# A change to a kernel

A Trainium2 kernel in raw Bass. Each change is traced through the code before it is run; then its result is given, and at the end why.

## The inputs

From the reference program:

~~~python
kernel_name = 'mk_adj_resnorm_d2_adj_r2_100cc3'
~~~

The reference program's inputs, by name, type and shape:

~~~text
x: float32 [8, 1024, 64]
adj: float32 [1024, 1024]
L0_gnn_weight: float32 [320, 64]
L0_gnn_bias: float32 [64]
L1_gnn_Wh: float32 [8, 64, 128]
L1_gnn_bh: float32 [8, 128]
L1_gnn_W_out: float32 [1024, 64]
L1_gnn_b_out: float32 [64]
~~~

## The kernel

This version passes the check below. Parts that the changes do not touch are left out, as marked.

~~~python
from contextlib import ExitStack
import concourse.bass as bass
from concourse import mybir
P = 128
ALU = mybir.AluOpType
ACT = mybir.ActivationFunctionType
F32 = mybir.dt.float32
F32R = mybir.dt.float32r
I32 = mybir.dt.int32
AX_X = mybir.AxisListType.X
NEG_INF = -1e16
NEVER = 1e30
LOWEST = -3e38
SLOPE = 0.01
EPS = 1e-5
BANK = 512
class Job:
    def __init__(self, pair, odd, shift=0):
        n = odd + shift
        self.pair = pair + n // 2
        self.odd = n % 2
        self.at = (pair, odd)
    def back(self, n):
        return Job(self.at[0], self.at[1], -n)
    def count(self, each, plus=0):
        return self.pair * (2 * each) + (self.odd * each + plus)
def wait(eng, sem, value):
    if isinstance(value, int) and value <= 0:
        return
    eng.wait_ge(sem, value)
def program(nc, x, adj, w0, b0, wh, bh, wout, bout, out):
    B, N, C = x.shape
    H, _, D = wh.shape
    NT = N // P
    HT = NT // 2
    JOBS1 = B * H
    JOBS = JOBS1 + B
    assert 2 * C == P and D == P and N == 2 * BANK and H % 2 == 0 and B % 2 == 0
    with ExitStack() as ctx:
        def sb(name, shape, dt=F32, to=ctx):
            return to.enter_context(nc.sbuf_tensor(name, shape, dt))
        def sem(name):
            return ctx.enter_context(nc.semaphore(name))
        x1_dram = nc.dram_tensor("x1_scratch", [B, P, NT * C], F32, kind="Internal").ap()
        graph = sb("graph", [P, NT, N])
        x_hi = sb("x_hi", [P, B, N], F32R)
        x_lo = sb("x_lo", [P, B, N], F32R)
        m_table = sb("m_table", [P, H, P], F32R)
        ident = sb("ident", [P, P])
        dup = sb("dup", [P, C])
        sel = sb("sel", [P, 2, P])
        head_bias = sb("head_bias", [P, H, 2])
        out_bias = sb("out_bias", [P, C])
        general = sb("general", [P, 1], I32)
        prologue(nc, ctx, sem, locals())
        attention(nc, ctx, sem, locals())
def prologue(nc, ctx, sem, env):
    x, adj, w0, b0, wh, bh, bout = (env[k] for k in ("x", "adj", "w0", "b0", "wh", "bh", "bout"))
    B, N, C, H, NT = (env[k] for k in ("B", "N", "C", "H", "NT"))
    graph, x_hi, x_lo, m_table, ident, dup, sel, head_bias, out_bias, general, x1_dram = (
        env[k] for k in ("graph", "x_hi", "x_lo", "m_table", "ident", "dup", "sel", "head_bias", "out_bias",
                         "general", "x1_dram"))
    BC = B * C
    NP = B // 2
    assert B == NT and B == H
    with ExitStack() as tmp:
        def sb(name, shape, dt=F32):
            return tmp.enter_context(nc.sbuf_tensor(name, shape, dt))
        bank = tmp.enter_context(nc.psum_tensor("pro_psum", [P, 8, BANK], F32))
# ... lines 70 to 79 left out
        rows = sb("rows", [P, 5, 2 * BC])
# ... lines 81 to 88 left out
        w_t = x1[:, 0]
# ... lines 90 to 125 left out
        s_m = sem("p_m")
        s_mhi = sem("p_m_high")
        s_mlo = sem("p_m_low")
        s_bad = sem("p_bad")
        s_badt = sem("p_bad_turned")
        s_setup = sem("p_setup_dve")
        block = tmp.enter_context(nc.Block())
        def adj_banks(t):
            return bank[:, 2 * (t % 2):2 * (t % 2) + 2, :].rearrange("p a (j n) -> p (a j) n", n=P)
        def x1_banks(t):
            return bank[:, 4 + 2 * (t % 2):6 + 2 * (t % 2), :].rearrange("p a (b n) -> p (a b) n", n=P)
        def u_banks(t):
            return bank[:, 4 * (t % 2):4 * (t % 2) + 4, 0:4 * C].rearrange("p b (k n) -> p b k n", k=2)
        m_banks = bank[:, 6:8, :].rearrange("p a (h n) -> p (a h) n", n=P)
        @block.sync
        def _(sp):
            for t in range(NT):
                sp.dma_start(graph[:, t, :], adj[t * P:(t + 1) * P, :]).then_inc(s_adj[t], 16)
            for t in range(NT):
                sp.wait_ge(s_x1, t + 1)
                sp.dma_start(x1_dram.rearrange("b p (t c) -> p t b c", c=C)[:, t], x1[:, t % 2, :, 0]
                             ).then_inc(s_st[t % 2], 16)
            for k in range(2):
                sp.wait_ge(s_st[k], 16 * (NT // 2))
        @block.scalar
        def _(act):
            for k in range(2):
                act.dma_start(wk[k * C:(k + 1) * C], w0.rearrange("(k c) o -> c k o", c=C)).then_inc(s_wk, 16)
            for b in range(B):
                act.dma_start(x0[:, :, b * C:(b + 1) * C],
                              x[b].rearrange("(t p) c -> p t c", p=P)).then_inc(s_x[b // 2], 16)
            act.dma_start(bias0[:], b0.rearrange("(a c) -> a c", a=1).broadcast_to([P, C])).then_inc(s_w, 16)
            act.dma_start(out_bias[:], bout.rearrange("(a c) -> a c", a=1).broadcast_to([P, C])).then_inc(s_w, 16)
            act.dma_start(w_rows, wh.rearrange("h c d -> c h d")).then_inc(s_w, 16)
            act.dma_start(bias_rows[:], bh).then_inc(s_w, 16)
            for b in range(NP):
                for t in range(2 * b, 2 * b + 2):
                    act.wait_ge(s_tr, t + 1)
                    nc.scalar.activation(adj_hi[:, :, t * P:(t + 1) * P], adj_banks(t), ACT.Copy).then_inc(s_ahi, 1)
                act.wait_ge(s_xtr, b + 1)
                nc.scalar.activation(xt[:, b], bank[:, 4 + 2 * (b % 2):6 + 2 * (b % 2), :].rearrange("p a n -> p (a n)"),
                                     ACT.Copy).then_inc(s_xtc, 1)
            for t in range(NT):
                act.wait_ge(s_u, t + 1)
                nc.scalar.activation(u_hi[:, t].rearrange("p (b n) -> p b n", b=NP), u_banks(t)[:, :, 1],
                                     ACT.Copy).then_inc(s_uc, 1)
            for t in range(NT):
                act.wait_ge(s_av, t + 1)
                nc.scalar.activation(v_hi[:, t], bank[:, t % 2, :], ACT.Copy).then_inc(s_vhi, 1)
            act.wait_ge(s_wtr, 1)
            for k in range(2):
                nc.scalar.activation(w_t[:, :, k, :], bank[:, 4, :].rearrange("p (h c) -> p h c", h=H),
                                     ACT.Copy).then_inc(s_wtc, 1)
            for k, factor in enumerate((1.0, -SLOPE)):
                nc.scalar.activation(head_bias[:, :, k], bank[:, 5, 0:H], ACT.Copy, scale=factor)
            act.wait_ge(s_m, 1)
            nc.scalar.activation(m_table[:], m_banks, ACT.Copy).then_inc(s_mhi, 1)
            def high_part(t):
                act.wait_ge(s_t1, t + 1)
                nc.scalar.activation(x_hi[:, :, t * P:(t + 1) * P], x1_banks(t), ACT.Copy).then_inc(s_hi, 1)
            for t in range(NT):
                if t >= 2:
                    high_part(t - 2)
                act.wait_ge(s_cen, t + 1)
                nc.scalar.activation(sq[:, t % 2], cen[:, t % 2], ACT.Square).then_inc(s_sq, 1)
            high_part(NT - 2)
            high_part(NT - 1)
        @block.gpsimd
        def _(pool):
            nc.gpsimd.memset(ident[:], 0.0)
            nc.gpsimd.memset(wbd[:], 0.0)
            nc.gpsimd.memset(sel[:], 0.0)
            nc.gpsimd.memset(half[:], -0.5).then_inc(s_blank, 1)
            pool.wait_ge(s_blank, 1)
            nc.gpsimd.affine_select(out=ident[:], in_=ident[:], compare_op=ALU.not_equal, fill=1.0, base=0,
                                    pattern=[[-1, P]], channel_multiplier=1).then_inc(s_id, 1)
            pool.wait_ge(s_w, 64)
            for t in range(NT):
                pool.wait_ge(s_ud, t + 1)
                nc.gpsimd.tensor_tensor(x0[:, t].rearrange("p (b c) -> p b c", b=B),
                                        x0[:, t].rearrange("p (b c) -> p b c", b=B),
                                        bias0[:].rearrange("p (a c) -> p a c", a=1).broadcast_to([P, B, C]),
                                        ALU.add).then_inc(s_own, 1)
            for t in range(NT):
                pool.wait_ge(s_sum, t + 1)
                nc.gpsimd.tensor_scalar(stat[:, t % 2, 1], stat[:, t % 2, 0], -1.0 / C, 0.0,
                                        ALU.mult, ALU.add).then_inc(s_lp, 1)
                pool.wait_ge(s_ssq, t + 1)
                nc.gpsimd.tensor_scalar(stat[:, t % 2, 3], stat[:, t % 2, 2], 1.0 / C, EPS,
                                        ALU.mult, ALU.add).then_inc(s_lp, 1)
                pool.wait_ge(s_lp, 3 * t + 2)
                nc.gpsimd.tensor_tensor(stat[:, t % 2, 3], stat[:, t % 2, 3], half[:], ALU.pow).then_inc(s_lp, 1)
        @block.vector
        def _(dve):
# ... lines 220 to 276 left out
            def low_part(t):
                dve.wait_ge(s_hi, t + 1)
                nc.vector.tensor_tensor(x_lo[:, :, t * P:(t + 1) * P], x1_banks(t),
                                        x_hi[:, :, t * P:(t + 1) * P].bitcast(F32), ALU.subtract).then_inc(s_lo, 1)
            residual(0)
            for t in range(NT):
# ... lines 283 to 290 left out
                    low_part(t - 2)
                if t == 0:
                    dve.wait_ge(s_mhi, 1)
                    nc.vector.tensor_tensor(m_table[C:P], m_banks[C:P], m_table[C:P].bitcast(F32),
                                            ALU.subtract).then_inc(s_mlo, 1)
                    dve.wait_ge(s_badt, 1)
                    nc.vector.tensor_reduce(badrow[:], bank[0:1, 2, 0:P], AX_X, ALU.max).then_inc(s_bad, 1)
                    dve.wait_ge(s_bad, 2 * NT + 6)
                    nc.vector.tensor_copy(general[0:1, :], badrow[:]).then_inc(s_bad, 1)
                dve.wait_ge(s_sq, t + 1)
                nc.vector.reduce_sum(stat[:, k, 2], sq[:, k], AX_X).then_inc(s_ssq, 1)
# ... lines 302 to 314 left out
        def _(pe):
# ... lines 316 to 373 left out
            for t in range(NT):
# ... lines 375 to 377 left out
                if t == 0:
                    pe.wait_ge(s_wtc, 2)
                    for h in range(H):
                        wt = w_t[:, h].rearrange("p k c -> p (k c)")
                        last = nc.tensor.matmul(m_banks[:, h, :], wt, wt, start=True, stop=True)
                    last.then_inc(s_m, 1)
                    pe.wait_ge(s_bad, 2 * NT + 5)
                    nc.tensor.transpose(bank[0:1, 2, 0:P], bad[:, 3:4], ident[:]).then_inc(s_badt, 1)
                if t >= 2:
                    turn_x1(t - 2)
            turn_x1(NT - 2)
            turn_x1(NT - 1)
def attention(nc, ctx, sem, env):
    wh, wout, out = (env[k] for k in ("wh", "wout", "out"))
    B, N, C, H, D, NT, HT, JOBS1, JOBS = (env[k] for k in ("B", "N", "C", "H", "D", "NT", "HT", "JOBS1", "JOBS"))
    graph, x_hi, x_lo, m_table, ident, dup, sel, head_bias, out_bias, general, x1_dram = (
        env[k] for k in ("graph", "x_hi", "x_lo", "m_table", "ident", "dup", "sel", "head_bias", "out_bias",
                         "general", "x1_dram"))
    def sb(name, shape, dt=F32):
        return ctx.enter_context(nc.sbuf_tensor(name, shape, dt))
    def ps(name, shape):
        return ctx.enter_context(nc.psum_tensor(name, shape, F32))
    scores = ps("scores", [P, 2, N])
    turned = ps("turned", [P, NT, P])
    mixed = ps("mixed", [P, BANK])
    small = ps("small", [P, BANK])
    gated = sb("gated", [P, 2, N])
    prob = sb("prob", [P, 4, N])
    prob_t = sb("prob_t", [P, 2, NT, BANK])
    y_parts = sb("y_parts", [P, 2, N], F32R)
    x_rows = sb("x_rows", [P, 2, NT * C])
    m_now = sb("m_now", [P, 2, P], F32R)
    bias_now = sb("bias_now", [P, 2, 2])
    w_now = sb("w_now", [P, 2, D])
    wout_now = sb("wout_now", [P, 2, C])
    recip_b = sb("recip_b", [P, 2, BANK])
    mixed_n = sb("mixed_n", [P, 2, BANK])
    head_neg = sb("head_neg", [P, 2, BANK])
    head_act = sb("head_act", [P, 2, BANK])
    h_acc = sb("h_acc", [P, B, BANK])
    y_raw = sb("y_raw", [P, BANK])
    row_max = sb("row_max", [P, NT])
    neg_max = sb("neg_max", [P, NT])
    mask_at = sb("mask_at", [P, NT])
    row_sum = sb("row_sum", [P, 2, NT])
    recip = sb("recip", [P, 2, NT])
    fin, fin2 = (head_neg[:, k].rearrange("p (t c) -> p t c", c=C) for k in range(2))
    x1_b, y_out = (head_act[:, k].rearrange("p (t c) -> p t c", c=C) for k in range(2))
    h_now = m_table[:, 0:BANK // P].rearrange("p h n -> p (h n)").bitcast(F32)
    stat = sb("fstat", [P, 4, NT])
    idle = sb("idle", [P, NT])
    consts = sb("consts", [P, 5, NT])
    s_scores = sem("scores_ready")
    s_gated = sem("gated_ready")
    s_shift = sem("shift_ready")
# ... lines 433 to 440 left out
    s_norm = sem("mixed_n_ready")
    s_post = sem("post_product_ready")
    s_raw = sem("head_split_ready")
    s_act = sem("head_act_ready")
    s_out1 = sem("wout_product_ready")
    s_acc = sem("h_acc_ready")
    s_zero = sem("h_acc_zeroed")
    s_y = sem("y_product_ready")
    s_yhi = sem("y_high_ready")
    s_ylo = sem("y_low_ready")
    s_hsp = sem("h_parts_spread")
    s_hrow = sem("h_rows_product_ready")
    s_hrc = sem("h_rows_ready")
    s_fin = sem("fin_ready")
    s_fd = sem("final_steps_dve")
    s_fs = sem("final_sums")
    s_fp = sem("final_steps_pool")
    s_m = [sem(f"m_loaded{k}") for k in range(2)]
    s_xr = [sem(f"x_rows_loaded{k}") for k in range(2)]
    s_wl = [sem(f"w_loaded{k}") for k in range(2)]
    s_x1 = sem("x1_b_loaded")
# ... lines 462 to 464 left out
    def kind(n):
        return 0 if n < 0 or n >= JOBS else 1 if n < JOBS1 else 2
    def run(eng, body):
        def one(n):
            body(Job(n // 2, n % 2), kind(n + 1), kind(n), kind(n - 1), kind(n - 2))
        for n in range(2):
            one(n)
        with eng.Fori(1, JOBS1 // 2 - 1) as pair:
            for odd in range(2):
                body(Job(pair, odd), 1, 1, 1, 1)
        for n in range(JOBS1 - 2, JOBS1 + 2):
            one(n)
        with eng.Fori(JOBS1 // 2 + 1, JOBS // 2 - 1) as pair:
            for odd in range(2):
                body(Job(pair, odd), 2, 2, 2, 2)
        for n in range(JOBS - 2, JOBS + 2):
            one(n)
    def batch(job, k):
        return job.pair // (H // 2) if k == 1 else (job.pair - JOBS1 // 2) * 2 + job.odd
    def head(job):
        return (job.pair % (H // 2)) * 2 + job.odd
    recip_dram = nc.dram_tensor("recip_scratch", [2, N], F32, kind="Internal").ap()
    block = ctx.enter_context(nc.Block())
    @block.sync
    def _(sp):
        def load_m(job):
            wait(sp, s_y, job.count(2, -2))
            sp.dma_start(m_now[:, job.odd].bitcast(F32), m_table[:, head(job)].bitcast(F32)).then_inc(s_m[job.odd], 16)
        def load_rows(job):
            wait(sp, s_mixed, job.count(2, -2))
            sp.dma_start(x_rows[:, job.odd], x1_dram[batch(job, 1)]).then_inc(s_xr[job.odd], 16)
        def load_weights(job):
            wait(sp, s_out1, job.count(1, -1))
            sp.dma_start(bias_now[:, job.odd], head_bias[:, head(job)]).then_inc(s_wl[job.odd], 16)
            for k in range(2):
                sp.dma_start(w_now[k * C:(k + 1) * C, job.odd], wh[head(job)]).then_inc(s_wl[job.odd], 16)
            sp.dma_start(wout_now[:, job.odd], wout.rearrange("(h d) c -> h d c", h=H)[head(job)]
                         ).then_inc(s_wl[job.odd], 16)
        def spread_recip(job, a):
            row = recip_dram[job.odd, a * BANK:(a + 1) * BANK]
            sp.wait_ge(s_recip, job.count(2, a + 1))
            with nc.allow_non_contiguous_dma(reason="512 numbers"):
                sp.dma_start(row.rearrange("(t p) -> p t", p=P), recip[:, job.odd, a * HT:(a + 1) * HT]
                             ).then_inc(s_rst, 16)
            sp.wait_ge(s_rst, job.count(32, 16 * a + 16))
            sp.dma_start(recip_b[:, a], row.rearrange("(k n) -> k n", k=1).broadcast_to([P, BANK])
                         ).then_inc(s_rbc[a], 16)
        def body(job, nxt, now, bef, bef2):
            if now == 1 and not (isinstance(job.pair, int) and job.pair == JOBS1 // 2 - 1):
                load_m(job.back(-2))
            if now == 1:
                load_rows(job)
            if bef:
                spread_recip(job.back(1), 1)
            if now == 1:
                load_weights(job)
            if now:
                spread_recip(job, 0)
            if bef2 == 2:
                j2 = job.back(2)
                b = batch(j2, 2)
                sp.wait_ge(s_fd, j2.count(5, 5 - 5 * JOBS1))
                sp.dma_start(out[b].rearrange("(t p) c -> p t c", p=P), y_out).then_inc(s_store, 16)
            if bef == 2:
                j1 = job.back(1)
                if isinstance(j1.pair, int) and j1.pair == JOBS1 // 2 and j1.odd == 0:
                    sp.wait_ge(s_out1, JOBS1)
                wait(sp, s_fd, j1.count(5, 0 - 5 * JOBS1))
                sp.dma_start(x1_b.rearrange("p t c -> p (t c)"), x1_dram[batch(j1, 2)]).then_inc(s_x1, 16)
        for n in range(2):
            load_m(Job(0, n))
        run(sp, body)
        sp.wait_ge(s_store, 16 * B)
    @block.tensor
    def _(pe):
        def y_product(job, k, a):
            cols = slice(a * BANK, (a + 1) * BANK)
            b = batch(job, k)
            if k == 1:
                if a == 0:
                    pe.wait_ge(s_m[job.odd], job.pair * 16 + 16)
                nc.tensor.matmul(small[:], m_now[:, job.odd], x_hi[:, b, cols], start=True, stop=False)
                nc.tensor.matmul(small[:], m_now[:, job.odd], x_lo[:, b, cols],
                                 start=False, stop=True).then_inc(s_y, 1)
            else:
                pe.wait_ge(s_acc, b * H + H)
                nc.tensor.matmul(small[:], sel[:, a], h_acc[:, b], start=True, stop=True).then_inc(s_y, 1)
        def post_product(job, k, a):
            pe.wait_ge(s_norm, job.count(2, a + 1))
            if k == 1:
                pe.wait_ge(s_wl[job.odd], job.pair * 64 + 64)
                nc.tensor.matmul(small[:], w_now[:, job.odd], mixed_n[:, a], start=True,
                                 stop=True).then_inc(s_post, 1)
            else:
                for i in range(HT):
                    last = nc.tensor.matmul(small[:, i * C:(i + 1) * C], mixed_n[:, a, i * P:(i + 1) * P],
                                            dup[:], start=True, stop=True)
                last.then_inc(s_post, 1)
        def post_free(job, k, a):
            if k == 1:
                wait(pe, s_raw, job.count(2, a + 1))
            elif k == 2:
                pe.wait_ge(s_fin, job.count(2, a + 1 - 2 * JOBS1))
        def body(job, nxt, now, bef, bef2):
            j1, j2, jn = job.back(1), job.back(2), job.back(-1)
            def mix(t):
                a, pair = t // HT, t % HT
                if pair == 0:
                    pe.wait_ge(s_prob_t, j1.count(NT, a * HT + HT))
                    wait(pe, s_norm, j1.count(2, a))
                if t == 0:
                    if bef == 1:
                        pe.wait_ge(s_xr[j1.odd], j1.pair * 16 + 16)
                    else:
                        pe.wait_ge(s_hrc, j1.count(1, 1 - JOBS1))
                for e in range(2):
                    m = 2 * pair + e
                    last = nc.tensor.matmul(mixed[e * C:(e + 1) * C, :], x_rows[:, j1.odd, m * C:(m + 1) * C],
                                            prob_t[:, a, m, :], start=(pair == 0), stop=(pair == HT - 1))
                if pair == HT - 1:
                    last.then_inc(s_mixed, 1)
            for t in range(NT):
                if bef and t % HT == HT - 1:
                    mix(t)
                if now:
                    wait(pe, s_gated, job.count(NT, t - 1))
                    if t == 0:
                        pe.wait_ge(s_ylo, job.count(2, 2))
                        if now == 2:
                            pe.wait_ge(s_hsp, job.count(4, 4 - 4 * JOBS1))
                    b = batch(job, now)
                    for a in range(2):
                        cols = slice(a * BANK, (a + 1) * BANK)
# ... lines 598 to 618 left out
                if t == 3 and now == 2:
                    if bef2 == 1:
                        pe.wait_ge(s_acc, j2.count(1, 1))
                    else:
                        post_free(j2, bef2, 1)
                    for i in range(HT):
                        last = nc.tensor.transpose(small[:, i * P:(i + 1) * P], h_now[:, i * P:(i + 1) * P], ident[:])
                    last.then_inc(s_hrow, 1)
                if t in (5, 6) and nxt:
                    if t == 5 and bef2 == 1:
                        pe.wait_ge(s_acc, j2.count(1, 1))
                    if t == 5 and now == 2:
                        pe.wait_ge(s_hrc, job.count(1, 1 - JOBS1))
                    wait(pe, s_yhi, jn.count(2, t - 5))
                    y_product(jn, nxt, t - 5)
                if t == 7 and bef:
                    if nxt:
                        pe.wait_ge(s_yhi, jn.count(2, 2))
                    else:
                        post_free(j2, bef2, 1)
                        if now == 2:
                            pe.wait_ge(s_hrc, job.count(1, 1 - JOBS1))
                    post_product(j1, bef, 0)
                if bef and t % HT == 0:
                    mix(t)
        y_product(Job(0, 0), 1, 0)
        pe.wait_ge(s_yhi, 1)
        y_product(Job(0, 0), 1, 1)
        run(pe, body)
    @block.scalar
    def _(act):
        def y_high(job, k, a):
            cols = slice(a * BANK, (a + 1) * BANK)
            act.wait_ge(s_y, job.count(2, a + 1))
            if k == 2:
                wait(act, s_hrow, job.count(1, -JOBS1))
                rows = slice(a * C, (a + 1) * C)
                nc.scalar.activation(h_now[rows, :], small[rows, :], ACT.Copy)
            nc.scalar.activation(y_parts[:, job.odd, cols], small[:], ACT.Copy)
            wait(act, s_ylo, job.count(2, a))
            nc.scalar.activation(y_raw[:], small[:], ACT.Copy).then_inc(s_yhi, 1)
        def head_out(job, a):
            act.wait_ge(s_post, job.count(2, a + 1))
            wait(act, s_out1, job.count(1, 0))
            nc.scalar.activation(head_act[:, a], small[:], ACT.Relu, bias=bias_now[:, job.odd, 0:1], scale=1.0)
            nc.scalar.activation(head_neg[:, a], small[:], ACT.Relu, bias=bias_now[:, job.odd, 1:2],
                                 scale=-SLOPE).then_inc(s_raw, 1)
        def body(job, nxt, now, bef, bef2):
            j1, j2, jn = job.back(1), job.back(2), job.back(-1)
            for t in range(NT):
                if (t >= 1 and now) or (t < 1 and bef):
                    act.wait_ge(s_shift, job.count(NT, t))
                    wait(act, s_turned, job.count(NT, t - 4))
                    k = (t - 1) % NT
                    nc.scalar.activation(prob[:, k % 4], gated[:, k % 2], ACT.Exp, bias=neg_max[:, k:k + 1],
                                         scale=1.0).then_inc(s_exp, 1)
                if (t >= 3 and now) or (t < 3 and bef):
                    k = (t - 3) % NT
                    act.wait_ge(s_turned, job.count(NT, t - 2))
                    if k % HT == 0:
                        wait(act, s_mixed, (job if t >= 3 else j1).count(2, k // HT - 1))
                    nc.scalar.activation(prob_t[:, k // HT, :, (k % HT) * P:(k % HT + 1) * P], turned[:],
                                         ACT.Copy).then_inc(s_prob_t, 1)
                if t == 1 and bef2 == 1:
                    head_out(j2, 1)
                if t == 3 and now == 2:
                    act.wait_ge(s_hrow, job.count(1, 1 - JOBS1))
                    act.wait_ge(s_mixed, job.count(2, -2))
                    nc.scalar.activation(x_rows[:, job.odd].rearrange("p (a i c) -> p i a c", a=2, c=C),
                                         small[:].rearrange("p (i a c) -> p i a c", a=2, c=C),
                                         ACT.Copy).then_inc(s_hrc, 1)
                if t in (5, 6) and nxt:
                    y_high(jn, nxt, t - 5)
                if t == 7 and bef == 1:
                    head_out(j1, 0)
        for a in range(2):
            y_high(Job(0, 0), 1, a)
        run(act, body)
    @block.gpsimd
    def _(pool):
        for k, value in enumerate((-1.0, -0.5, -1.0 / C, 1.0 / C, EPS)):
            nc.gpsimd.memset(consts[:, k], value).then_inc(s_consts, 1)
        pool.wait_ge(s_consts, 5)
        def y_low(job, k, a, shifts):
            cols = slice(a * BANK, (a + 1) * BANK)
            pool.wait_ge(s_yhi, job.count(2, a + 1))
            wait(pool, s_shift, shifts)
            if k == 2:
                pool.wait_ge(s_hsp, job.count(4, 2 * a + 2 - 4 * JOBS1))
            nc.gpsimd.tensor_tensor(y_parts[C:P, job.odd, cols], y_raw[C:P, :],
                                    y_parts[C:P, job.odd, cols].bitcast(F32), ALU.subtract).then_inc(s_ylo, 1)
            pool.wait_ge(s_ylo, job.count(2, a + 1))
        def leaky(job, a):
            pool.wait_ge(s_raw, job.count(2, a + 1))
            nc.gpsimd.tensor_tensor(head_act[:, a], head_act[:, a], head_neg[:, a], ALU.subtract).then_inc(s_act, 1)
        def body(job, nxt, now, bef, bef2):
            j1, j2, jn = job.back(1), job.back(2), job.back(-1)
            for t in range(NT):
                if now:
                    pool.wait_ge(s_gated, job.count(NT, t + 1))
                    nc.gpsimd.tensor_tensor(neg_max[:, t:t + 1], row_max[:, t:t + 1], consts[:, 0, 0:1], ALU.mult)
                    nc.gpsimd.tensor_scalar(mask_at[:, t:t + 1], row_max[:, t:t + 1], 0.0, NEVER, ALU.is_le,
                                            ALU.mult).then_inc(s_shift, 1)
                if t == 2 and bef2 == 1:
                    leaky(j2, 1)
                if t in (5, 6) and nxt:
                    y_low(jn, nxt, t - 5, job.count(NT, t + 1))
                if t == 7 and bef == 1:
                    leaky(j1, 0)
                if bef2 == 2 and t == 3:
                    pool.wait_ge(s_fs, j2.count(2, 1 - 2 * JOBS1))
                    nc.gpsimd.tensor_tensor(stat[:, 1], stat[:, 0], consts[:, 2], ALU.mult).then_inc(s_fp, 1)
                if bef2 == 2 and t == 4:
                    pool.wait_ge(s_fs, j2.count(2, 2 - 2 * JOBS1))
                    nc.gpsimd.tensor_tensor(stat[:, 3], stat[:, 2], consts[:, 3], ALU.mult).then_inc(s_fp, 1)
                    pool.wait_ge(s_fp, j2.count(4, 2 - 4 * JOBS1))
                    nc.gpsimd.tensor_tensor(stat[:, 3], stat[:, 3], consts[:, 4], ALU.add).then_inc(s_fp, 1)
                    pool.wait_ge(s_fp, j2.count(4, 3 - 4 * JOBS1))
                    nc.gpsimd.tensor_tensor(stat[:, 3], stat[:, 3], consts[:, 1], ALU.pow).then_inc(s_fp, 1)
        for a in range(2):
            y_low(Job(0, 0), 1, a, 0)
        run(pool, body)
    @block.vector
    def _(dve):
        def h_parts(job, a):
            cols = slice(a * BANK, (a + 1) * BANK)
            dve.wait_ge(s_yhi, job.count(2, a + 1))
            nc.vector.tensor_scalar(x_hi[:, batch(job, 2), cols], y_parts[:, job.odd, cols].bitcast(F32), 1.0, None,
                                    ALU.mult).then_inc(s_hsp, 1)
            nc.vector.tensor_tensor(x_lo[:, batch(job, 2), cols], y_raw[:],
                                    y_parts[:, job.odd, cols].bitcast(F32), ALU.subtract).then_inc(s_hsp, 1)
        def reciprocals(job, a):
            dve.wait_ge(s_prob, job.count(NT, a * HT + HT))
            cols = slice(a * HT, (a + 1) * HT)
            nc.vector.reciprocal(recip[:, job.odd, cols], row_sum[:, job.odd, cols]).then_inc(s_recip, 1)
        def normalise(job, a):
            dve.wait_ge(s_mixed, job.count(2, a + 1))
            dve.wait_ge(s_rbc[a], job.count(16, 16))
            wait(dve, s_post, job.count(2, a - 1))
            nc.vector.tensor_tensor(mixed_n[:, a], mixed[:], recip_b[:, a], ALU.mult).then_inc(s_norm, 1)
        def accumulate(job):
            dve.wait_ge(s_out1, job.count(1, 1))
            wait(dve, s_acc, job.count(1, 0))
            b = batch(job, 1)
            nc.vector.tensor_tensor(h_acc[:, b], small[:], h_acc[:, b], ALU.add).then_inc(s_acc, 1)
        def final_rows(job, a):
            dve.wait_ge(s_post, job.count(2, a + 1))
# ... lines 766 to 773 left out
        def spread(row):
            return row.rearrange("p (t c) -> p t c", c=1).broadcast_to([P, NT, C])
# ... lines 776 to 852 left out
                                out=gated[:, t % 2], in0=gated[:, t % 2], in1=zeros, scale=1.0, scalar=LOWEST,
                                op0=ALU.add, op1=ALU.max, accum_out=row_max[:, t:t + 1]).then_inc(s_gated, 1)
            run(dve, body)
        nc.vector.memset(h_acc[:], 0.0).then_inc(s_zero, 1)
        dve.wait_ge(s_zero, 1)
        flag = dve.value_load(general[0:1, 0:1], min_val=0, max_val=1)
        with dve.If(flag == 0):
# ... lines 860 to 862 left out
_INS = ['x', 'adj', 'L0_gnn_weight', 'L0_gnn_bias', 'L1_gnn_Wh', 'L1_gnn_bh', 'L1_gnn_W_out', 'L1_gnn_b_out']
def kernel(**inputs):
# ... lines 865 to 870 left out
    for name in _INS:
        a = _np.ascontiguousarray(inputs[name])
        arrays[f"in_{name}"] = a
        args.append(nc.dram_tensor(f"in_{name}", a.shape, _mybir.dt.from_np(a.dtype), kind="ExternalInput").ap())
    args.append(nc.dram_tensor("out_0", inputs['x'].shape, _mybir.dt.float32, kind="ExternalOutput").ap())
# ... lines 876 to 879 left out
~~~

## The check

Each version is built for the chip and then run in the instruction-level simulator with its race detector on. The run must end, and the outputs must be finite and agree with the reference within bounds. A version can fail by a data race, a semaphore race, a deadlock, NaN or inf, wrong values, a read of memory that it has not written, or a refusal by the build. The simulator fills memory that was never written with NaN and refuses most reads of bytes that still belong to an earlier tile.

## Change 1, to the kernel above

~~~diff
--- before.py
+++ after.py
@@ -45,7 +45,8 @@
         graph = sb("graph", [P, NT, N])
         x_hi = sb("x_hi", [P, B, N], F32R)
         x_lo = sb("x_lo", [P, B, N], F32R)
-        m_table = sb("m_table", [P, H, P], F32R)
+        m_table = sb("m_table", [P, H // 2, 2, C], F32R)
+        m_now = sb("m_now", [P, P], F32R)
         ident = sb("ident", [P, P])
         dup = sb("dup", [P, C])
         sel = sb("sel", [P, 2, P])
@@ -57,9 +58,9 @@
 def prologue(nc, ctx, sem, env):
     x, adj, w0, b0, wh, bh, bout = (env[k] for k in ("x", "adj", "w0", "b0", "wh", "bh", "bout"))
     B, N, C, H, NT = (env[k] for k in ("B", "N", "C", "H", "NT"))
-    graph, x_hi, x_lo, m_table, ident, dup, sel, head_bias, out_bias, general, x1_dram = (
-        env[k] for k in ("graph", "x_hi", "x_lo", "m_table", "ident", "dup", "sel", "head_bias", "out_bias",
-                         "general", "x1_dram"))
+    graph, x_hi, x_lo, m_table, m_now, ident, dup, sel, head_bias, out_bias, general, x1_dram = (
+        env[k] for k in ("graph", "x_hi", "x_lo", "m_table", "m_now", "ident", "dup", "sel", "head_bias",
+                         "out_bias", "general", "x1_dram"))
     BC = B * C
     NP = B // 2
     assert B == NT and B == H
@@ -126,6 +127,7 @@
         s_m = sem("p_m")
         s_mhi = sem("p_m_high")
         s_mlo = sem("p_m_low")
+        s_mfirst = sem("p_m_first")
         s_bad = sem("p_bad")
         s_badt = sem("p_bad_turned")
         s_setup = sem("p_setup_dve")
@@ -136,7 +138,7 @@
             return bank[:, 4 + 2 * (t % 2):6 + 2 * (t % 2), :].rearrange("p a (b n) -> p (a b) n", n=P)
         def u_banks(t):
             return bank[:, 4 * (t % 2):4 * (t % 2) + 4, 0:4 * C].rearrange("p b (k n) -> p b k n", k=2)
-        m_banks = bank[:, 6:8, :].rearrange("p a (h n) -> p (a h) n", n=P)
+        m_bank = bank[:, 6, :].rearrange("p (h k c) -> p h k c", k=2, c=C)
         @block.sync
         def _(sp):
             for t in range(NT):
@@ -145,8 +147,12 @@
                 sp.wait_ge(s_x1, t + 1)
                 sp.dma_start(x1_dram.rearrange("b p (t c) -> p t b c", c=C)[:, t], x1[:, t % 2, :, 0]
                              ).then_inc(s_st[t % 2], 16)
+            sp.wait_ge(s_mlo, 1)
+            sp.dma_start(m_now[:].bitcast(F32), m_table[:, 0].bitcast(F32).rearrange("p k c -> p (k c)")
+                         ).then_inc(s_mfirst, 16)
             for k in range(2):
                 sp.wait_ge(s_st[k], 16 * (NT // 2))
+            sp.wait_ge(s_mfirst, 16)
         @block.scalar
         def _(act):
             for k in range(2):
@@ -179,7 +185,7 @@
             for k, factor in enumerate((1.0, -SLOPE)):
                 nc.scalar.activation(head_bias[:, :, k], bank[:, 5, 0:H], ACT.Copy, scale=factor)
             act.wait_ge(s_m, 1)
-            nc.scalar.activation(m_table[:], m_banks, ACT.Copy).then_inc(s_mhi, 1)
+            nc.scalar.activation(m_table[:], m_bank, ACT.Copy).then_inc(s_mhi, 1)
             def high_part(t):
                 act.wait_ge(s_t1, t + 1)
                 nc.scalar.activation(x_hi[:, :, t * P:(t + 1) * P], x1_banks(t), ACT.Copy).then_inc(s_hi, 1)
@@ -291,7 +297,7 @@
                     low_part(t - 2)
                 if t == 0:
                     dve.wait_ge(s_mhi, 1)
-                    nc.vector.tensor_tensor(m_table[C:P], m_banks[C:P], m_table[C:P].bitcast(F32),
+                    nc.vector.tensor_tensor(m_table[C:P], m_bank[C:P], m_table[C:P].bitcast(F32),
                                             ALU.subtract).then_inc(s_mlo, 1)
                     dve.wait_ge(s_badt, 1)
                     nc.vector.tensor_reduce(badrow[:], bank[0:1, 2, 0:P], AX_X, ALU.max).then_inc(s_bad, 1)
@@ -379,7 +385,7 @@
                     pe.wait_ge(s_wtc, 2)
                     for h in range(H):
                         wt = w_t[:, h].rearrange("p k c -> p (k c)")
-                        last = nc.tensor.matmul(m_banks[:, h, :], wt, wt, start=True, stop=True)
+                        last = nc.tensor.matmul(m_bank[:, h // 2, h % 2, :], wt, w_t[:, h, 0, :], start=True, stop=True)
                     last.then_inc(s_m, 1)
                     pe.wait_ge(s_bad, 2 * NT + 5)
                     nc.tensor.transpose(bank[0:1, 2, 0:P], bad[:, 3:4], ident[:]).then_inc(s_badt, 1)
@@ -390,9 +396,9 @@
 def attention(nc, ctx, sem, env):
     wh, wout, out = (env[k] for k in ("wh", "wout", "out"))
     B, N, C, H, D, NT, HT, JOBS1, JOBS = (env[k] for k in ("B", "N", "C", "H", "D", "NT", "HT", "JOBS1", "JOBS"))
-    graph, x_hi, x_lo, m_table, ident, dup, sel, head_bias, out_bias, general, x1_dram = (
-        env[k] for k in ("graph", "x_hi", "x_lo", "m_table", "ident", "dup", "sel", "head_bias", "out_bias",
-                         "general", "x1_dram"))
+    graph, x_hi, x_lo, m_table, m_now, ident, dup, sel, head_bias, out_bias, general, x1_dram = (
+        env[k] for k in ("graph", "x_hi", "x_lo", "m_table", "m_now", "ident", "dup", "sel", "head_bias",
+                         "out_bias", "general", "x1_dram"))
     def sb(name, shape, dt=F32):
         return ctx.enter_context(nc.sbuf_tensor(name, shape, dt))
     def ps(name, shape):
@@ -406,16 +412,15 @@
     prob_t = sb("prob_t", [P, 2, NT, BANK])
     y_parts = sb("y_parts", [P, 2, N], F32R)
     x_rows = sb("x_rows", [P, 2, NT * C])
-    m_now = sb("m_now", [P, 2, P], F32R)
     bias_now = sb("bias_now", [P, 2, 2])
     w_now = sb("w_now", [P, 2, D])
     wout_now = sb("wout_now", [P, 2, C])
     recip_b = sb("recip_b", [P, 2, BANK])
-    mixed_n = sb("mixed_n", [P, 2, BANK])
+    mixed_n = sb("mixed_n", [P, BANK])
     head_neg = sb("head_neg", [P, 2, BANK])
     head_act = sb("head_act", [P, 2, BANK])
     h_acc = sb("h_acc", [P, B, BANK])
-    y_raw = sb("y_raw", [P, BANK])
+    y_raw = sb("y_raw", [P, N])
     row_max = sb("row_max", [P, NT])
     neg_max = sb("neg_max", [P, NT])
     mask_at = sb("mask_at", [P, NT])
@@ -423,7 +428,7 @@
     recip = sb("recip", [P, 2, NT])
     fin, fin2 = (head_neg[:, k].rearrange("p (t c) -> p t c", c=C) for k in range(2))
     x1_b, y_out = (head_act[:, k].rearrange("p (t c) -> p t c", c=C) for k in range(2))
-    h_now = m_table[:, 0:BANK // P].rearrange("p h n -> p (h n)").bitcast(F32)
+    h_now = m_table[:].rearrange("p h k c -> p (h k c)").bitcast(F32)
     stat = sb("fstat", [P, 4, NT])
     idle = sb("idle", [P, NT])
     consts = sb("consts", [P, 5, NT])
@@ -446,8 +451,13 @@
     s_acc = sem("h_acc_ready")
     s_zero = sem("h_acc_zeroed")
     s_y = sem("y_product_ready")
+    s_yraw = sem("y_raw_ready")
     s_yhi = sem("y_high_ready")
-    s_ylo = sem("y_low_ready")
+    s_ylow = sem("y_low_ready")
+    s_ylo = [sem(f"y_low_moved{k}") for k in range(2)]
+    s_h = sem("h_product_ready")
+    s_hhi = sem("h_high_ready")
+    s_hlo = sem("h_low_ready")
     s_hsp = sem("h_parts_spread")
     s_hrow = sem("h_rows_product_ready")
     s_hrc = sem("h_rows_ready")
@@ -455,7 +465,7 @@
     s_fd = sem("final_steps_dve")
     s_fs = sem("final_sums")
     s_fp = sem("final_steps_pool")
-    s_m = [sem(f"m_loaded{k}") for k in range(2)]
+    s_m = sem("m_loaded")
     s_xr = [sem(f"x_rows_loaded{k}") for k in range(2)]
     s_wl = [sem(f"w_loaded{k}") for k in range(2)]
     s_x1 = sem("x1_b_loaded")
@@ -479,6 +489,10 @@
                 body(Job(pair, odd), 2, 2, 2, 2)
         for n in range(JOBS - 2, JOBS + 2):
             one(n)
+    def pair_ahead(job):
+        return job.odd == 0 and not (isinstance(job.pair, int) and job.pair >= JOBS1 // 2 - 1)
+    def own_rows(job):
+        return slice(job.odd * C, (job.odd + 1) * C)
     def batch(job, k):
         return job.pair // (H // 2) if k == 1 else (job.pair - JOBS1 // 2) * 2 + job.odd
     def head(job):
@@ -487,9 +501,14 @@
     block = ctx.enter_context(nc.Block())
     @block.sync
     def _(sp):
-        def load_m(job):
-            wait(sp, s_y, job.count(2, -2))
-            sp.dma_start(m_now[:, job.odd].bitcast(F32), m_table[:, head(job)].bitcast(F32)).then_inc(s_m[job.odd], 16)
+        def load_m(pair):
+            sp.wait_ge(s_y, pair * 2)
+            sp.dma_start(m_now[:].bitcast(F32),
+                         m_table[:, pair % (H // 2)].bitcast(F32).rearrange("p k c -> p (k c)")).then_inc(s_m, 16)
+        def move_low(job):
+            sp.wait_ge(s_ylow, job.count(1, 1))
+            other = slice((1 - job.odd) * C, (2 - job.odd) * C)
+            sp.dma_start(y_parts[other, job.odd].bitcast(F32), y_raw[own_rows(job), :]).then_inc(s_ylo[job.odd], 16)
         def load_rows(job):
             wait(sp, s_mixed, job.count(2, -2))
             sp.dma_start(x_rows[:, job.odd], x1_dram[batch(job, 1)]).then_inc(s_xr[job.odd], 16)
@@ -510,12 +529,14 @@
             sp.dma_start(recip_b[:, a], row.rearrange("(k n) -> k n", k=1).broadcast_to([P, BANK])
                          ).then_inc(s_rbc[a], 16)
         def body(job, nxt, now, bef, bef2):
-            if now == 1 and not (isinstance(job.pair, int) and job.pair == JOBS1 // 2 - 1):
-                load_m(job.back(-2))
+            if now == 1 and pair_ahead(job):
+                load_m(job.pair + 1)
             if now == 1:
                 load_rows(job)
             if bef:
                 spread_recip(job.back(1), 1)
+            if nxt == 1:
+                move_low(job.back(-1))
             if now == 1:
                 load_weights(job)
             if now:
@@ -531,33 +552,29 @@
                     sp.wait_ge(s_out1, JOBS1)
                 wait(sp, s_fd, j1.count(5, 0 - 5 * JOBS1))
                 sp.dma_start(x1_b.rearrange("p t c -> p (t c)"), x1_dram[batch(j1, 2)]).then_inc(s_x1, 16)
-        for n in range(2):
-            load_m(Job(0, n))
+        move_low(Job(0, 0))
         run(sp, body)
         sp.wait_ge(s_store, 16 * B)
     @block.tensor
     def _(pe):
-        def y_product(job, k, a):
+        def y_product(pair, a):
             cols = slice(a * BANK, (a + 1) * BANK)
-            b = batch(job, k)
-            if k == 1:
-                if a == 0:
-                    pe.wait_ge(s_m[job.odd], job.pair * 16 + 16)
-                nc.tensor.matmul(small[:], m_now[:, job.odd], x_hi[:, b, cols], start=True, stop=False)
-                nc.tensor.matmul(small[:], m_now[:, job.odd], x_lo[:, b, cols],
-                                 start=False, stop=True).then_inc(s_y, 1)
-            else:
-                pe.wait_ge(s_acc, b * H + H)
-                nc.tensor.matmul(small[:], sel[:, a], h_acc[:, b], start=True, stop=True).then_inc(s_y, 1)
+            b = pair // (H // 2)
+            nc.tensor.matmul(small[:], m_now[:], x_hi[:, b, cols], start=True, stop=False)
+            nc.tensor.matmul(small[:], m_now[:], x_lo[:, b, cols], start=False, stop=True).then_inc(s_y, 1)
+        def h_product(job, a):
+            b = batch(job, 2)
+            pe.wait_ge(s_acc, b * H + H)
+            nc.tensor.matmul(small[:], sel[:, a], h_acc[:, b], start=True, stop=True).then_inc(s_h, 1)
         def post_product(job, k, a):
             pe.wait_ge(s_norm, job.count(2, a + 1))
             if k == 1:
                 pe.wait_ge(s_wl[job.odd], job.pair * 64 + 64)
-                nc.tensor.matmul(small[:], w_now[:, job.odd], mixed_n[:, a], start=True,
+                nc.tensor.matmul(small[:], w_now[:, job.odd], mixed_n[:], start=True,
                                  stop=True).then_inc(s_post, 1)
             else:
                 for i in range(HT):
-                    last = nc.tensor.matmul(small[:, i * C:(i + 1) * C], mixed_n[:, a, i * P:(i + 1) * P],
+                    last = nc.tensor.matmul(small[:, i * C:(i + 1) * C], mixed_n[:, i * P:(i + 1) * P],
                                             dup[:], start=True, stop=True)
                 last.then_inc(s_post, 1)
         def post_free(job, k, a):
@@ -588,10 +605,12 @@
                     mix(t)
                 if now:
                     wait(pe, s_gated, job.count(NT, t - 1))
-                    if t == 0:
-                        pe.wait_ge(s_ylo, job.count(2, 2))
-                        if now == 2:
-                            pe.wait_ge(s_hsp, job.count(4, 4 - 4 * JOBS1))
+                    if t == 0 and now == 1:
+                        pe.wait_ge(s_yhi, job.count(1, 1))
+                        pe.wait_ge(s_ylo[job.odd], job.pair * 16 + 16)
+                    if t == 0 and now == 2:
+                        pe.wait_ge(s_hlo, job.count(2, 2 - 2 * JOBS1))
+                        pe.wait_ge(s_hsp, job.count(4, 4 - 4 * JOBS1))
                     b = batch(job, now)
                     for a in range(2):
                         cols = slice(a * BANK, (a + 1) * BANK)
@@ -624,39 +643,55 @@
                     for i in range(HT):
                         last = nc.tensor.transpose(small[:, i * P:(i + 1) * P], h_now[:, i * P:(i + 1) * P], ident[:])
                     last.then_inc(s_hrow, 1)
-                if t in (5, 6) and nxt:
-                    if t == 5 and bef2 == 1:
-                        pe.wait_ge(s_acc, j2.count(1, 1))
+                if t == 5 and bef2 == 1:
+                    pe.wait_ge(s_acc, j2.count(1, 1))
+                if t in (5, 6) and now == 1 and pair_ahead(job):
+                    if t == 5:
+                        pe.wait_ge(s_m, job.pair * 16 + 16)
+                    else:
+                        pe.wait_ge(s_yraw, job.pair * 2 + 3)
+                    y_product(job.pair + 1, t - 5)
+                if t in (5, 6) and nxt == 2:
                     if t == 5 and now == 2:
                         pe.wait_ge(s_hrc, job.count(1, 1 - JOBS1))
-                    wait(pe, s_yhi, jn.count(2, t - 5))
-                    y_product(jn, nxt, t - 5)
+                    wait(pe, s_hhi, jn.count(2, t - 5 - 2 * JOBS1))
+                    h_product(jn, t - 5)
                 if t == 7 and bef:
-                    if nxt:
-                        pe.wait_ge(s_yhi, jn.count(2, 2))
-                    else:
+                    if now == 1 and pair_ahead(job):
+                        pe.wait_ge(s_yraw, job.pair * 2 + 4)
+                    elif nxt == 2:
+                        pe.wait_ge(s_hhi, jn.count(2, 2 - 2 * JOBS1))
+                    elif nxt == 0:
                         post_free(j2, bef2, 1)
                         if now == 2:
                             pe.wait_ge(s_hrc, job.count(1, 1 - JOBS1))
                     post_product(j1, bef, 0)
                 if bef and t % HT == 0:
                     mix(t)
-        y_product(Job(0, 0), 1, 0)
-        pe.wait_ge(s_yhi, 1)
-        y_product(Job(0, 0), 1, 1)
+        y_product(0, 0)
+        pe.wait_ge(s_yraw, 1)
+        y_product(0, 1)
         run(pe, body)
     @block.scalar
     def _(act):
-        def y_high(job, k, a):
+        def y_copy(pair, a):
+            act.wait_ge(s_y, pair * 2 + (a + 1))
+            nc.scalar.activation(y_raw[:, a * BANK:(a + 1) * BANK], small[:], ACT.Copy).then_inc(s_yraw, 1)
+        def y_high(job):
+            rows = own_rows(job)
+            act.wait_ge(s_yraw, job.pair * 2 + 2)
+            nc.scalar.activation(y_parts[rows, job.odd], y_raw[rows, :], ACT.Copy).then_inc(s_yhi, 1)
+        def h_high(job, a):
             cols = slice(a * BANK, (a + 1) * BANK)
-            act.wait_ge(s_y, job.count(2, a + 1))
-            if k == 2:
-                wait(act, s_hrow, job.count(1, -JOBS1))
-                rows = slice(a * C, (a + 1) * C)
-                nc.scalar.activation(h_now[rows, :], small[rows, :], ACT.Copy)
+            act.wait_ge(s_h, job.count(2, a + 1 - 2 * JOBS1))
+            wait(act, s_hrow, job.count(1, -JOBS1))
+            rows = slice(a * C, (a + 1) * C)
+            nc.scalar.activation(h_now[rows, :], small[rows, :], ACT.Copy)
             nc.scalar.activation(y_parts[:, job.odd, cols], small[:], ACT.Copy)
-            wait(act, s_ylo, job.count(2, a))
-            nc.scalar.activation(y_raw[:], small[:], ACT.Copy).then_inc(s_yhi, 1)
+            if isinstance(job.pair, int) and job.pair == JOBS1 // 2 and job.odd == 0:
+                act.wait_ge(s_ylo[1], JOBS1 // 2 * 16)
+            wait(act, s_hlo, job.count(2, a - 1 - 2 * JOBS1))
+            nc.scalar.activation(y_raw[:, cols], small[:], ACT.Copy).then_inc(s_hhi, 1)
         def head_out(job, a):
             act.wait_ge(s_post, job.count(2, a + 1))
             wait(act, s_out1, job.count(1, 0))
@@ -687,27 +722,40 @@
                     nc.scalar.activation(x_rows[:, job.odd].rearrange("p (a i c) -> p i a c", a=2, c=C),
                                          small[:].rearrange("p (i a c) -> p i a c", a=2, c=C),
                                          ACT.Copy).then_inc(s_hrc, 1)
-                if t in (5, 6) and nxt:
-                    y_high(jn, nxt, t - 5)
+                if t == 1 and nxt == 1:
+                    y_high(jn)
+                if t in (5, 6) and now == 1 and pair_ahead(job):
+                    if t == 5:
+                        act.wait_ge(s_ylo[1], job.pair * 16 + 16)
+                    y_copy(job.pair + 1, t - 5)
+                if t in (5, 6) and nxt == 2:
+                    h_high(jn, t - 5)
                 if t == 7 and bef == 1:
                     head_out(j1, 0)
         for a in range(2):
-            y_high(Job(0, 0), 1, a)
+            y_copy(0, a)
+        y_high(Job(0, 0))
         run(act, body)
     @block.gpsimd
     def _(pool):
+        nc.gpsimd.memset(h_acc[:], 0.0).then_inc(s_zero, 1)
         for k, value in enumerate((-1.0, -0.5, -1.0 / C, 1.0 / C, EPS)):
             nc.gpsimd.memset(consts[:, k], value).then_inc(s_consts, 1)
         pool.wait_ge(s_consts, 5)
-        def y_low(job, k, a, shifts):
+        def y_low(job, shifts):
+            rows = own_rows(job)
+            pool.wait_ge(s_yhi, job.count(1, 1))
+            wait(pool, s_shift, shifts)
+            nc.gpsimd.tensor_tensor(y_raw[rows, :], y_raw[rows, :], y_parts[rows, job.odd].bitcast(F32),
+                                    ALU.subtract).then_inc(s_ylow, 1)
+            pool.wait_ge(s_ylow, job.count(1, 1))
+        def h_low(job, a, shifts):
             cols = slice(a * BANK, (a + 1) * BANK)
-            pool.wait_ge(s_yhi, job.count(2, a + 1))
-            wait(pool, s_shift, shifts)
-            if k == 2:
-                pool.wait_ge(s_hsp, job.count(4, 2 * a + 2 - 4 * JOBS1))
-            nc.gpsimd.tensor_tensor(y_parts[C:P, job.odd, cols], y_raw[C:P, :],
-                                    y_parts[C:P, job.odd, cols].bitcast(F32), ALU.subtract).then_inc(s_ylo, 1)
-            pool.wait_ge(s_ylo, job.count(2, a + 1))
+            pool.wait_ge(s_hsp, job.count(4, 2 * a + 2 - 4 * JOBS1))
+            pool.wait_ge(s_shift, shifts)
+            nc.gpsimd.tensor_tensor(y_parts[C:P, job.odd, cols], y_raw[C:P, cols],
+                                    y_parts[C:P, job.odd, cols].bitcast(F32), ALU.subtract).then_inc(s_hlo, 1)
+            pool.wait_ge(s_hlo, job.count(2, a + 1 - 2 * JOBS1))
         def leaky(job, a):
             pool.wait_ge(s_raw, job.count(2, a + 1))
             nc.gpsimd.tensor_tensor(head_act[:, a], head_act[:, a], head_neg[:, a], ALU.subtract).then_inc(s_act, 1)
@@ -721,8 +769,10 @@
                                             ALU.mult).then_inc(s_shift, 1)
                 if t == 2 and bef2 == 1:
                     leaky(j2, 1)
-                if t in (5, 6) and nxt:
-                    y_low(jn, nxt, t - 5, job.count(NT, t + 1))
+                if t == 2 and nxt == 1:
+                    y_low(jn, job.count(NT, t + 1))
+                if t in (5, 6) and nxt == 2:
+                    h_low(jn, t - 5, job.count(NT, t + 1))
                 if t == 7 and bef == 1:
                     leaky(j1, 0)
                 if bef2 == 2 and t == 3:
@@ -735,17 +785,16 @@
                     nc.gpsimd.tensor_tensor(stat[:, 3], stat[:, 3], consts[:, 4], ALU.add).then_inc(s_fp, 1)
                     pool.wait_ge(s_fp, j2.count(4, 3 - 4 * JOBS1))
                     nc.gpsimd.tensor_tensor(stat[:, 3], stat[:, 3], consts[:, 1], ALU.pow).then_inc(s_fp, 1)
-        for a in range(2):
-            y_low(Job(0, 0), 1, a, 0)
+        y_low(Job(0, 0), 0)
         run(pool, body)
     @block.vector
     def _(dve):
         def h_parts(job, a):
             cols = slice(a * BANK, (a + 1) * BANK)
-            dve.wait_ge(s_yhi, job.count(2, a + 1))
+            dve.wait_ge(s_hhi, job.count(2, a + 1 - 2 * JOBS1))
             nc.vector.tensor_scalar(x_hi[:, batch(job, 2), cols], y_parts[:, job.odd, cols].bitcast(F32), 1.0, None,
                                     ALU.mult).then_inc(s_hsp, 1)
-            nc.vector.tensor_tensor(x_lo[:, batch(job, 2), cols], y_raw[:],
+            nc.vector.tensor_tensor(x_lo[:, batch(job, 2), cols], y_raw[:, cols],
                                     y_parts[:, job.odd, cols].bitcast(F32), ALU.subtract).then_inc(s_hsp, 1)
         def reciprocals(job, a):
             dve.wait_ge(s_prob, job.count(NT, a * HT + HT))
@@ -754,8 +803,8 @@
         def normalise(job, a):
             dve.wait_ge(s_mixed, job.count(2, a + 1))
             dve.wait_ge(s_rbc[a], job.count(16, 16))
-            wait(dve, s_post, job.count(2, a - 1))
-            nc.vector.tensor_tensor(mixed_n[:, a], mixed[:], recip_b[:, a], ALU.mult).then_inc(s_norm, 1)
+            wait(dve, s_post, job.count(2, a))
+            nc.vector.tensor_tensor(mixed_n[:], mixed[:], recip_b[:, a], ALU.mult).then_inc(s_norm, 1)
         def accumulate(job):
             dve.wait_ge(s_out1, job.count(1, 1))
             wait(dve, s_acc, job.count(1, 0))
@@ -853,7 +902,6 @@
                                 out=gated[:, t % 2], in0=gated[:, t % 2], in1=zeros, scale=1.0, scalar=LOWEST,
                                 op0=ALU.add, op1=ALU.max, accum_out=row_max[:, t:t + 1]).then_inc(s_gated, 1)
             run(dve, body)
-        nc.vector.memset(h_acc[:], 0.0).then_inc(s_zero, 1)
         dve.wait_ge(s_zero, 1)
         flag = dve.value_load(general[0:1, 0:1], min_val=0, max_val=1)
         with dve.If(flag == 0):
~~~

### Trace

1. Hunks in order. The asserts give C=64, N=1024, B=H=NT=8, HT=4, JOBS1=64, JOBS=72.
- `m_table` becomes [P,4,2,64]; `m_now` [P,P] moves to `program`; the env lists follow.
- New `s_mfirst`; `m_bank` is bank 6 only; SP preloads pair 0.
- ACT, DVE and PE prologue lines use `m_bank`; the moving operand is `w_t[:, h, 0, :]`.
- `mixed_n` is single, `y_raw` is [P,N], `h_now` covers all of `m_table`.
- New `s_yraw`, `s_ylow`, `s_ylo[2]`, `s_h`, `s_hhi`, `s_hlo`; single `s_m`.
- `pair_ahead`, `own_rows`; SP `load_m(pair)` and `move_low`.
- PE `y_product`/`h_product`, new waits at t=0, 5, 6, 7.
- ACT `y_copy`/`y_high`/`h_high`; Pool `y_low`/`h_low`.
- DVE `h_parts`, `normalise`; the `h_acc` memset moves to Pool.

2. Space per partition: `m_table` −2048, `m_now` −512, `mixed_n` −2048, `y_raw` +2048, net −2560 B in `attention` and −1536 B in `prologue`. Both shrink.

3. The m table. Each matmul writes [128,64]; 8×64 = 512 fp32 fills bank 6. The Trainium skill, "PSUM — Partial Sum Buffer", says a first matmul clears bits and not data, so eight single matmuls on disjoint columns keep their results. Rows 0:64 hold the high part, rows 64:128 the low part. SP's preload follows `sp.wait_ge(s_mlo, 1)`; DVE's subtract followed `s_mhi`, so both halves are written. `sp.wait_ge(s_mfirst, 16)` completes it inside the prologue block.

4. Values. `m_now` columns are (head parity, c), so `small` rows 0:64 are the even head and rows 64:128 the odd head, matching `own_rows`. Head 2·(pair%4)+odd matches `m_table[:, pair % 4]` and `head(job)`; `b = pair // 4` matches `batch`. An odd job now holds high on 64:128 and low on 0:64. In `y_product` the high and low rows of m both contract against `x_hi`, which requires its halves to be duplicates, so the swap leaves a 128-row sum unchanged. The score matmul itself is left out.

5. Operand legality. Pool's `y_low` touches only SBUF, with both inputs and the output on `rows`. `move_low` is issued from SP into an F32R tile. The Trainium skill, "DMA: Bandwidth & Descriptors", says a float32r destination casts and casts need GpSimd; `.bitcast(F32)` makes it F32 to F32, [64,1024] on both sides, a plain copy.

6. `s_m` and `m_now`. Can a load overwrite weights in use? Job 0: `load_m(1)` waits `s_y`≥2, the two opening products; PE waits `s_m`≥16 at t=5. Job 20: `load_m(11)` waits 22, PE waits 176. Job 60: `load_m(31)` waits 62, PE waits 496, the 31st load. Job 62 is excluded by `pair_ahead`. Each load is issued after products that followed the previous `s_m` wait, so one DMA is in flight.

7. The y chain. Opening: `y_copy(0,0..1)` gives `s_yraw`=2, `y_high` waits 2, `y_low` waits `s_yhi`≥1, `move_low` waits `s_ylow`≥1, PE waits `s_yhi`≥1 and `s_ylo[0]`≥16. Job 0, t=1: `y_high(job 1)` needs `s_yraw`≥2 and reads rows 64:128, disjoint from Pool's rows 0:64. Job 1: `y_high(job 2)` needs 4, raised at job 0, t=6. Job 62 prepares job 63 with 64 = 2×32 copies. `s_ylo[odd]` reaches 16(pair+1), the value PE waits for.

8. Can `y_copy(p+1)` overwrite `y_raw` under a DMA read? The odd job's move is covered by `act.wait_ge(s_ylo[1], job.pair * 16 + 16)`. The even job's move was awaited by PE at t=0, and `y_copy` waits `s_y` from a later matmul. Both reads have landed. The next increment of either `s_ylo` needs ACT's t=1 of a later job, so no wait can be met by a second DMA.

9. Can `y_high(jn)` at t=1 overwrite `y_parts[:, jn.odd]` while job n−1's scores read it? ACT first waits `s_shift`≥8n+1, Pool waited `s_gated`≥8n+1, which derives from job n's first scores. The Trainium skill, "TensorE: Matmul & The Clock Gate", states matmuls end in program order, so job n−1's are finished. DVE's wait on `s_scores` is left out and untouched. `move_low` comes later in the same chain.

10. `small`. The removed waits were on `s_yhi`.
- Even job, t=5: `s_acc` when `bef2 == 1`; job 0 is covered by `s_yhi`≥1, which follows `s_yraw`≥2.
- t=6 waits 2p+3, t=7 waits 2p+4.
- Odd jobs from 3 to 61, and job 62, t=7: the last user is `accumulate(j2)`, now awaited at t=5.
- Job 1, t=7 has no direct wait, and the last reader is `y_copy(1,1)` at job 0, t=6. `mix(4)` waits `s_prob_t`≥8, raised by ACT at job 1, t=2. PE also passed `mix(7)` and `s_norm`. The ACT queue is strict FIFO and the increment that `mix(4)` waits for comes after that read on it, so that read precedes the product.

11. Transition. Job 63, t=5: `h_product(64,0)` follows `s_acc`≥62; the `s_hhi` value is 0. `h_high` writes `h_now` (4·2·64 = 512 columns) over `m_table`; the last DMA reading it was awaited at job 60. `y_raw` is guarded by `s_ylo[1]`≥512, the 32nd move. Job 65: a=0 waits `s_hlo`≥1, a=1 waits 2, which are job 64's `h_low` on the same columns; those waited `s_hsp`, so DVE's reads are finished too. `h_low` lost its `s_yhi` wait but reaches `s_hhi` through `h_parts`. Job 71 needs `s_hlo`≥16 = 2×8.

12. `mixed_n`. `normalise(j,a)` waits `s_post`≥2j+a, the completion of the previous reader; `post_product` waits `s_norm`. A cycle would arise if `normalise(j,1)` stood before DVE work that PE needs ahead of `post_product(j1, bef, 0)` at t=7. The DVE body that places `normalise` and `reciprocals` is left out.

13. SP order. `move_low(n+1)` follows `load_rows` (`s_mixed`≥2n−2, PE at job n−1, t=7) and `spread_recip(j1,1)`, fed by the Exp at ACT t=0. It needs Pool t=2, which needs ACT t=1; its consumers are ACT t=5 and PE's next t=0. `load_weights` slips later but is read at t=7 of the next job. The printed lines form no cycle.

14. `h_acc`: Pool's memset raises `s_zero`, and `dve.wait_ge(s_zero, 1)` stays ahead of `accumulate`.

15. Weighing. All counts match on first, middle and last trips, shapes agree and space shrinks. The riskiest new access is `y_copy` overwriting `y_raw` while `move_low` reads it, closed by `act.wait_ge(s_ylo[1], job.pair * 16 + 16)` and PE's t=0 wait on `s_ylo[job.odd]`. What remains open lies in the omitted DVE placement of step 12 and in six extra semaphores, neither shown to fail. The version is expected to pass.

Verdict before the run: it passes the check (chance of passing: 75 in 100).

### Result

The version failed with a data race.

~~~text
RaceCondition: Serialization hazard (Pool instruction with Q7 core 4 reading SBUF partitions 64-79 then Pool instruction with Q7 core 0 reading SBUF partitions 64-79): the earlier instruction is Pool instruction #91 and engine Pool is only synchronized with Pool instructions through #90 when the current instruction issues; two Q7 cores both reading, or both writing, the same 16 SBUF partitions at the same time can corrupt data and hang the Pool engine (seen on trn2 hardware). Make the Pool engine wait for the earlier instruction's completion before it issues the current one.
Earlier instruction:
I-4693 :  PL TensorTensor wait:S[head_split_ready]>=R[Pool_tmp_4690] out=[dt.float32@head_act_set+512:[[1024, 128], [1, 512]]] in=[dt.float32@head_act_set+512:[[1024, 128], [1, 512]], dt.float32@head_neg_set+512:[[1024, 128], [1, 512]]] op=AluOpType.subtract  update:S[head_act_ready]++1
Current instruction:
I-4700 :  PL TensorTensor wait:S[shift_ready]>=R[Pool_tmp_4681] out=[dt.float32@y_raw_set+65536:[[1024, 64], [1, 1024]]] in=[dt.float32@y_raw_set+65536:[[1024, 64], [1, 1024]], dt.float32@y_parts_set+132096:[[2048, 64], [1, 1024]]] op=AluOpType.subtract  update:S[y_low_ready]++1
~~~

## Trying a fix

The message pairs two Pool instructions. The earlier, #91, is `leaky(j2, 1)`: 128 partitions of `head_act`, so Q7 core 4 serves partitions 64-79. The current one is `y_low(jn, ...)` of an odd job: 64 partitions of `y_raw` from 64, so core 0 serves 64-79. Change 1 moved `y_low` to t == 2, directly behind `leaky`. Its `s_shift` wait of `job.count(NT, t + 1)` covers the `mask_at` write, #90, and nothing later; `s_yhi` comes from ACT. The old place, t 5 and 6, had a newer `s_shift` increment behind `leaky`. Pool must wait for `leaky` itself, whose `s_act` increment gives 2*job + a + 1. A wait inside `leaky` guards both calls. `h_low` also starts at partition 64, but its `s_shift` wait at t 5 or 6 already covers all Pool work before it.

~~~diff
--- before.py
+++ after.py
@@ -760,4 +760,5 @@
             pool.wait_ge(s_raw, job.count(2, a + 1))
             nc.gpsimd.tensor_tensor(head_act[:, a], head_act[:, a], head_neg[:, a], ALU.subtract).then_inc(s_act, 1)
+            pool.wait_ge(s_act, job.count(2, a + 1))
         def body(job, nxt, now, bef, bef2):
             j1, j2, jn = job.back(1), job.back(2), job.back(-1)
~~~

After the patch `leaky` has completed before `y_low` issues, so cores 4 and 0 no longer meet on partitions 64-79. The count is 2*job + 1, then 2*job + 2, one increment per call, provided that no left-out line raises `s_act`, which is likely. The wait needs only the instruction just issued, so it adds no cycle. The remaining risk is a fault hidden later: the transition at job 64, the loop trips, or the unrounded low part moved by DMA. Chance of passing: 82 in 100.

The patched version passed the check.

The pass confirms that `leaky` was the uncovered instruction and that no other fault stops the check; the patched version was not run on a chip. The patch cures the fault and keeps the whole change. It orders a little more than needed: behind `leaky(j1, 0)` at t = 7, and at t = 2 wherever no odd job's `y_low` follows, Pool gives up issuing its next instruction while `leaky` runs. A wait for the same count placed only in front of an odd job's `y_low` would be enough.

## Why change 1 failed

The deciding rule comes from the message: two Q7 cores must not both read, or both write, the same 16 partitions at once, and it reports harm on trn2. The Trainium skill, "GPSIMD Engine Reference", says consecutive Pool instructions are no barrier between cores. In the original kernel `y_low` ran at t = 5 and 6, directly behind the instruction whose `s_shift` increment it waited for.

The trace in hindsight. Step 5 closed Pool's new instruction on legality alone: "Pool's `y_low` touches only SBUF, with both inputs and the output on `rows`." Step 7 followed its wait on `s_yhi`, and the wait of `move_low` on `s_ylow`, across engines. No step listed Pool's queue at t = 2, or examined `wait(pool, s_shift, shifts)`.

The printed code showed the purpose of that wait: `y_low` reads nothing that `s_shift` announces, and it ends by waiting on its own semaphore. The two waits fence a 64-partition instruction from Pool's 128-partition ones on both sides. Writing out the order `tensor_scalar`, `leaky(j2, 1)`, `y_low` would have shown `leaky` inside the fence whenever `bef2 == 1` and `nxt == 1`. The cores clash there only where `jn` is odd, because the rows of an even job start at partition 0, as those of `leaky` do.

The counts in steps 2, 6, 7, 10 and 11 hold on recount. Step 12 left a possible cycle open, and the patched version ran to its end without one. Step 15 named the wrong riskiest access.

To carry over. The Q7 cores are counted from the start partition of the operand. When a GpSimd instruction is moved in Pool's queue, list the Pool instructions before and after it whose operands start at another partition and reach the same partitions through another core. Check that a wait on a completion or an explicit drain orders each such pair in which both read, or both write, those partitions, even where the tensors are disjoint.
